# A change to a kernel

A Trainium2 kernel in Tile. Each change is traced through the code before it is run; then its result is given, and at the end why.

## The inputs

From the reference program:

~~~python
kernel_name = 'mk_flamingo_gated_d1_seqx_r4_0f3247'
~~~

The reference program's inputs, by name, type and shape:

~~~text
x: float32 [16, 112, 256]
ctx_768: float32 [16, 375, 192]
mask_BxS2_bf1: bool [16, 375]
g_xattn: float32 [1]
g_ffn: float32 [1]
L0_xattn_Wq: float32 [256, 256]
L0_xattn_Wk: float32 [192, 256]
L0_xattn_Wv: float32 [192, 256]
L0_xattn_Wo: float32 [256, 256]
L0_ffn_router_w: float32 [8, 256]
L0_ffn_gate_w: float32 [8, 256, 512]
L0_ffn_gate_b: float32 [8, 512]
L0_ffn_up_w: float32 [8, 256, 512]
L0_ffn_up_b: float32 [8, 512]
L0_ffn_down_w: float32 [8, 512, 256]
L0_ffn_down_b: float32 [8, 256]
~~~

## The kernel

This version passes the check below. Parts that the changes do not touch are left out, as marked.

~~~python
from contextlib import ExitStack
import concourse.bass as bass
import concourse.tile as tile
from concourse import mybir
from concourse.masks import make_identity
from concourse._compat import with_exitstack
F32 = mybir.dt.float32
I32 = mybir.dt.int32
AF = mybir.ActivationFunctionType
ALU = mybir.AluOpType
AX = mybir.AxisListType
PSUM = bass.MemoryType.PSUM
def merge(*lists):
    order = [
        ((i + 0.5) / len(steps), n, i) for n, steps in enumerate(lists) for i in range(len(steps))
    ]
    for _, n, i in sorted(order):
        lists[n][i]()
@with_exitstack
def kernel_body(
    ctx: ExitStack,
    tc: tile.TileContext,
# ... lines 23 to 26 left out
    g_ffn: bass.AP,
    wq: bass.AP,
    wk: bass.AP,
    wv: bass.AP,
# ... lines 31 to 39 left out
):
    nc = tc.nc
    B, N, D = x.shape
    C, M = ctxT.shape[1], ctxT.shape[2]
    H, HD = 16, 16
    E, _, F = gate_w.shape
    KD = D // 128
    CW = C - 128
    NG = H // 4
    R_MAX, R_MASK = HD, HD + 1
    KC = 125
    NKC = M // KC
    NF = F // 128
    T = B * N
    TOP = 2
    BLK = 128
    CAP = T
    NBLK = TOP * T // BLK + E - 1
    BMAX = CAP // BLK
    FIRST = B - 5
    NA = -(-(TOP * FIRST * N - E * (BLK - 1)) // BLK)
    NB = NBLK - NA
    MAIN = NB - 3
    SURE = -(-(TOP * T - E * (BLK - 1)) // BLK) - NA
    WB = 2 * F + D
    EPS = 1e-5
    BIG = 1e30
    PE, SP = mybir.EngineType.PE, mybir.EngineType.SP
    DVE, ACT = mybir.EngineType.DVE, mybir.EngineType.Activation
    POOL = mybir.EngineType.Pool
    const = ctx.enter_context(tc.tile_pool(name="const", bufs=1))
    small = ctx.enter_context(tc.tile_pool(name="small", bufs=2))
    wpool = ctx.enter_context(tc.tile_pool(name="w", bufs=1))
    dram = ctx.enter_context(tc.tile_pool(name="dram", bufs=1, space=bass.MemoryType.DRAM))
    normed = dram.tile([T, D], F32, name="normed", tag="normed")
    routed = dram.tile([E * CAP, 2], F32, name="routed", tag="routed")
    total = dram.tile([T + BLK, D], F32, name="total", tag="total")
    bias_d = dram.tile([E, WB], F32, name="bias_d", tag="bias_d")
    wg = wpool.tile([128, E, KD, F], F32, name="wg", tag="wg")
    wu = wpool.tile([128, E, KD, F], F32, name="wu", tag="wu")
    wd = wpool.tile([128, E, NF, D], F32, name="wd", tag="wd")
    def load_w(e):
        return [
            lambda: nc.scalar.dma_start(
                out=wg[:, e], in_=gate_w[e].rearrange("(k p) f -> p k f", p=128)
            ),
            lambda: nc.scalar.dma_start(
                out=wu[:, e], in_=up_w[e].rearrange("(k p) f -> p k f", p=128)
            ),
            lambda: nc.scalar.dma_start(
                out=wd[:, e], in_=down_w[e].rearrange("(k p) d -> p k d", p=128)
            ),
        ]
    ident = const.tile([128, 128], F32)
    make_identity(nc, ident)
    mhalf = const.tile([128, 1], F32)
    nc.gpsimd.memset(mhalf, -0.5)
    tiny = const.tile([128, 1], F32)
    nc.gpsimd.memset(tiny, 1e-9)
    rwT = const.tile([128, KD, E], F32)
    ones = const.tile([128, 128], F32)
    nc.gpsimd.memset(ones, 1.0)
    ahead = const.tile([N, N], F32)
    nc.gpsimd.affine_select(
        out=ahead, in_=ones[:N, :N], compare_op=ALU.is_gt, fill=0.0, base=0,
        pattern=[[1, N]], channel_multiplier=-1,
    )
    region = const.tile([128, E], F32)
    for e in range(E):
        nc.gpsimd.memset(region[:, e : e + 1], float(e * CAP))
    number_i = const.tile([N, B], I32)
    nc.gpsimd.iota(number_i, pattern=[[N, B]], base=0, channel_multiplier=1)
    number = const.tile([N, B], F32)
    nc.gpsimd.tensor_copy(number, number_i)
    lane_i = const.tile([128, 1], I32)
    nc.gpsimd.iota(lane_i, pattern=[[0, 1]], base=0, channel_multiplier=1)
    lane = const.tile([128, 1], F32)
    nc.gpsimd.tensor_copy(lane, lane_i)
    index_i = const.tile([128, NBLK], I32)
    nc.gpsimd.iota(index_i, pattern=[[1, NBLK]], base=0, channel_multiplier=0)
    index = const.tile([128, NBLK], F32)
    nc.gpsimd.tensor_copy(index, index_i)
    upto = const.tile([128, E, E], F32)
    nc.gpsimd.affine_select(
        out=upto, in_=ones[:, : E * E].rearrange("p (e i) -> p e i", i=E),
        compare_op=ALU.is_ge, fill=0.0, base=0, pattern=[[1, E], [-1, E]], channel_multiplier=0,
    )
    clear = const.tile([128, D], F32)
    nc.gpsimd.memset(clear, 0.0)
    counts = [const.tile([N, E], F32, name=f"counts{i}") for i in range(2)]
    nc.gpsimd.memset(counts[0], 0.0)
    with tc.tile_pool(name="lconst", bufs=1) as lc, tc.tile_pool(
        name="l2", bufs=2
    ) as l2, tc.tile_pool(name="pt", bufs=3) as ptp, tc.tile_pool(
        name="ps_s", bufs=2, space=PSUM
    ) as ps_s, tc.tile_pool(name="ps_m", bufs=3, space=PSUM) as ps_m, tc.tile_pool(
        name="ps_o", bufs=1, space=PSUM
    ) as ps_o, tc.manual_schedule(engines={PE, SP, DVE, ACT}), ExitStack() as room:
        ac = room.enter_context(tc.tile_pool(name="aconst", bufs=1))
        a2 = room.enter_context(tc.tile_pool(name="a2", bufs=2))
        ctx_tiles, xas, xss = {}, {}, {}
        def load_wide(tile, rows):
            nc.sync.dma_start(out=tile[:, 0, :], in_=rows[:128])
            for i in range(2):
                nc.sync.dma_start(out=tile[i * CW : (i + 1) * CW, 1, :], in_=rows[128:])
        def load_ctx(b):
            c = a2.tile([128, 2, M], F32, name=f"c_{b}", tag="c", bufs=3)
            load_wide(c, ctxT[b])
            ctx_tiles[b] = c
        def load_xa(b, q=nc.sync):
            xas[b] = a2.tile([N, D], F32, name=f"xa_{b}", tag="xa", bufs=3)
            q.dma_start(out=xas[b], in_=x[b])
        def load_xs(b):
            xss[b] = l2.tile([N, D], F32, name=f"xs_{b}", tag="xs", bufs=3)
            nc.sync.dma_start(out=xss[b], in_=x[b])
        mu = ac.tile([B, M], mybir.dt.uint8)
        nc.sync.dma_start(out=mu, in_=mask)
        load_xa(0, nc.scalar)
        load_ctx(0)
        stage_q = ac.tile([128, KD, D], F32, name="stage_q")
        nc.scalar.dma_start(out=stage_q, in_=wq.rearrange("(k p) d -> p k d", p=128))
        wk_sb = ac.tile([128, 2, D], F32)
        load_wide(wk_sb, wk)
        load_xa(1, nc.scalar)
        load_ctx(1)
        wv_sb = ac.tile([128, 2, D], F32)
        load_wide(wv_sb, wv)
        load_xa(2, nc.scalar)
        gates = const.tile([128, 2], F32)
        wo_sb = lc.tile([128, KD, D], F32)
        stage_b = ac.tile([128, 2, E * NF], F32, name="stage_b")
        def load_more():
            nc.sync.dma_start(out=gates[:, 0:1], in_=g_xattn.partition_broadcast(128))
            nc.sync.dma_start(out=gates[:, 1:2], in_=g_ffn.partition_broadcast(128))
            nc.sync.dma_start(out=wo_sb, in_=wo.rearrange("(k p) d -> p k d", p=128))
            nc.sync.dma_start(out=rwT, in_=routerT.rearrange("(k p) e -> p k e", p=128))
            nc.sync.dma_start(out=stage_b[:, 0, :], in_=gate_bT)
            nc.sync.dma_start(out=stage_b[:, 1, :], in_=up_bT)
            nc.sync.dma_start(out=bias_d[:, 2 * F :], in_=down_b)
            nc.sync.dma_start(out=total[T : T + BLK], in_=clear)
            nc.sync.dma_start(
                out=routed.rearrange("(p r) w -> p (r w)", p=128),
                in_=clear[:, : E * CAP * 2 // 128],
            )
        wqp = ac.tile([128, KD * H, 32], F32)
        nc.gpsimd.memset(wqp, 0.0)
        nc.gpsimd.tensor_copy(
            wqp[:, :, 0:HD], stage_q.rearrange("p k (h d) -> p (k h) d", d=HD)
        )
        id4 = ident.rearrange("p (r d) -> p r d", d=32)
        row_max = ac.tile([128, 1], F32)
        nc.vector.reduce_sum(row_max, id4[:, :, R_MAX], axis=AX.X)
        row_mask = ac.tile([128, 1], F32)
        nc.vector.reduce_sum(row_mask, id4[:, :, R_MASK], axis=AX.X)
        k_sb = [
            (lc if i == (B - 1) % 3 else ac).tile([128, NG, M], F32, name=f"k{i}")
            for i in range(3)
        ]
        v_sb = [
            (lc if i == (B - 1) % 2 else ac).tile([KC, NKC, H // 2, 3, HD], F32, name=f"v{i}")
            for i in range(2)
        ]
        mt = ac.tile([N, NG, 4, 32], F32)
        def set_keys(i):
            nc.scalar.copy(
                k_sb[i].rearrange("p g m -> p (g m)"), row_max.to_broadcast([128, NG * M])
            )
        set_keys(0)
        scrap = lc.tile([1, 1], F32)
        iota_e = lc.tile([N, E], F32)
        valid = ac.tile([B, 1], F32)
        nc.vector.reduce_max(valid, mu, axis=AX.X)
        valid_b = ac.tile([B, 128], F32)
        nc.vector.tensor_copy(valid_b, valid.to_broadcast([B, 128]))
        low = ac.tile([B, 1], F32)
        nc.vector.tensor_scalar(low, valid, BIG, None, ALU.mult)
        vps = ps_m.tile([128, 512], F32, name="vps", tag="m")
        nc.tensor.transpose(vps[:, :B], valid_b, ident[:B, :B])
        q_scale = ac.tile([128, B], F32)
        mb = ac.tile([B, M], F32)
        tg = const.tile([128, 2], F32)
        def bias_rows():
            for i in range(2):
                bps = ps_m.tile([128, 512], F32, name=f"bps{i}", tag="m")
                nc.tensor.transpose(bps[: E * NF, :128], stage_b[:, i, :], ident)
                bsb = small.tile([E * NF, 128], F32, name=f"bsb{i}", tag=f"bsb{i}", bufs=1)
                nc.scalar.copy(bsb, bps[: E * NF, :128])
                nc.sync.dma_start(
                    out=bias_d[:, i * F : (i + 1) * F].rearrange("e (k p) -> e k p", p=128),
                    in_=bsb,
                )
        st = [{} for _ in range(B)]
        pairs = [{} for _ in range(B // 2)]
        def apart(ins, b, what):
            if b >= FIRST:
                tc.declare_no_dep(ins.ins, group=what + "_first", reason="rows of others")
                tc.add_to_no_dep_group(what + "_late", ins.ins)
        def first(ins, j, what):
            if j < NA:
                tc.declare_no_dep(ins.ins, group=what + "_late", reason="rows of others")
                tc.add_to_no_dep_group(what + "_first", ins.ins)
        def ln_stats(s, src):
            stats = small.tile([N, nc.vector.BN_STATS_DIM], F32, name="stats", tag="stats")
            nc.vector.bn_stats(stats, src)
            s["mv"] = small.tile([N, nc.vector.BN_AGGR_DIM], F32, name="mv", tag="mv", bufs=4)
            nc.vector.bn_aggr(s["mv"], stats)
            ve = small.tile([N, 1], F32, name="ve", tag="ve")
            nc.vector.tensor_scalar_add(ve, s["mv"][:, 1:2], EPS)
            s["rstd"] = small.tile([N, 1], F32, name="rstd", tag="rstd", bufs=4)
            nc.gpsimd.tensor_tensor(s["rstd"], ve, mhalf[:N], ALU.pow)
        def ln_apply(s, src, dst):
            nc.vector.tensor_scalar(
                dst, src, s["mv"][:, 0:1], s["rstd"], ALU.subtract, ALU.mult
            )
        def norm_a(b):
            ln_stats(st[b], xas[b])
        def norm_b(b):
            st[b]["xn"] = a2.tile([N, D], F32, name=f"xn_{b}", tag="xn")
            ln_apply(st[b], xas[b], st[b]["xn"])
        def turn_x(b):
            pr = pairs[b // 2]
            if b % 2 == 0:
                pr["xnT"] = a2.tile([128, KD, 2, N], F32, name=f"xnT_{b}", tag="xnT")
            ps = ps_m.tile([128, 512], F32, name=f"xt_{b}", tag="m")
            for k in range(KD):
                nc.tensor.transpose(
                    ps[:, k * N : (k + 1) * N],
                    st[b]["xn"][:, k * 128 : (k + 1) * 128],
                    ident[:N, :N],
                )
            nc.scalar.activation(
                pr["xnT"][:, :, b % 2, :],
                ps[:, : KD * N].rearrange("p (k n) -> p k n", n=N),
                AF.Copy,
                scale=q_scale[:, b : b + 1],
            )
        def queries(b):
            pr, u = pairs[b // 2], b % 2
            if u == 0:
                pr["q1"] = a2.tile([128, NG, 2 * N], F32, name=f"q1_{b}", tag="q1")
            ps = ps_m.tile([128, 512], F32, name=f"q_{b}", tag="m")
            for j in range(2):
                g = 2 * u + j
                for k in range(KD):
                    nc.tensor.matmul(
                        ps[:, j * 2 * N : (j + 1) * 2 * N],
                        lhsT=wqp[:, k * H + 4 * g : k * H + 4 * g + 4, :],
                        rhs=pr["xnT"][:, k],
                        start=(k == 0),
                        stop=(k == KD - 1),
                    )
            nc.vector.tensor_scalar(
                pr["q1"][:, 2 * u : 2 * u + 2, :],
                ps[:, : 4 * N].rearrange("p (j n) -> p j n", j=2),
                row_mask,
                None,
                ALU.add,
            )
        def masks(b):
            for r in range(4):
                row = 32 * r + R_MASK
                nc.sync.dma_start(
                    out=k_sb[b % 3][row : row + 1],
                    in_=mb[b : b + 1].unsqueeze(1).to_broadcast([1, NG, M]),
                )
        def keys(b, j):
            c = ctx_tiles[b]
            if j == 0:
                st[b]["kc"] = a2.tile([128, 2, M], F32, name=f"kc_{b}", tag="kc", bufs=1)
            ps = st[b]["kp", j] = ps_m.tile([128, 512], F32, name=f"kp_{b}_{j}", tag="m")
            nc.tensor.matmul(
                ps[:, :M], lhsT=wk_sb[:, 0, j * 128 : (j + 1) * 128], rhs=c[:, 0, :],
                start=True, stop=False,
            )
        def keys_end(b):
            c = ctx_tiles[b]
            for j in range(2):
                rows = slice(j * CW, (j + 1) * CW)
                nc.tensor.matmul(
                    st[b]["kp", j][:, :M],
                    lhsT=wk_sb[rows, 1, j * 128 : (j + 1) * 128],
                    rhs=c[rows, 1, :],
                    start=False, stop=True,
                )
            for j in range(2):
                keys_out(b, j)
        def keys_out(b, j):
            ps = st[b]["kp", j]
            nc.scalar.copy(st[b]["kc"][:, j, :], ps[:, :M])
            if j == 1:
                kt, kc = k_sb[b % 3], st[b]["kc"]
                for r in range(4):
                    for gh in range(2):
                        q = nc.scalar if b == 0 and gh else nc.sync
                        q.dma_start(
                            out=kt[32 * r : 32 * r + HD, gh : NG : 2, :],
                            in_=kc[64 * gh + 16 * r : 64 * gh + 16 * r + HD],
                        )
        def values(b, chunks):
            ct = ctx_tiles[b]
            pss = []
            for c in chunks:
                ps = ps_m.tile([128, 512], F32, name=f"vp_{b}_{c}", tag="m")
                pss.append(ps)
                nc.tensor.matmul(
                    ps[:KC, :D], lhsT=ct[:, 0, c * KC : (c + 1) * KC], rhs=wv_sb[:, 0, :],
                    start=True, stop=False,
                )
            for i, (c, ps) in enumerate(zip(chunks, pss)):
                rows = slice(i * CW, (i + 1) * CW)
                nc.tensor.matmul(
                    ps[:KC, :D],
                    lhsT=ct[rows, 1, c * KC : (c + 1) * KC],
# ... lines 353 to 355 left out
            for c, ps in zip(chunks, pss):
                nc.scalar.copy(
                    v_sb[b % 2][:, c, :, 0:3:2, :],
                    ps[:KC, :D].rearrange("p (h t d) -> p h t d", t=2, d=HD),
                )
        def maxima(b, u):
            g, rp = divmod(u, 2)
            q1, kt = pairs[b // 2]["q1"], k_sb[b % 3]
            ps = ps_s.tile([128, 2, 512], F32, name=f"s_{b}_{u}", tag="s")
            def head(j):
                rows = slice(32 * (2 * rp + j), 32 * (2 * rp + j) + 32)
                nc.tensor.matmul(
                    ps[:N, j, :M],
                    lhsT=q1[rows, g, (b % 2) * N : (b % 2 + 1) * N],
                    rhs=kt[rows, g, :],
                    start=True,
                    stop=True,
                )
            def empty():
                nc.vector.reduce_max(
                    mt[:, g, 2 * rp : 2 * rp + 2, R_MAX], ps[:N, :, :M], axis=AX.X
                )
            return [lambda j=j: head(j) for j in range(2)], empty
        def q_less_max(b):
            ps = ps_m.tile([128, 512], F32, name=f"mt_{b}", tag="m")
            for g in range(NG):
                nc.tensor.transpose(
                    ps[:, g * N : (g + 1) * N],
                    mt[:, g].rearrange("p r d -> p (r d)"),
                    ident[:N, :N],
                )
            st[b]["q2"] = l2.tile([128, NG, N], F32, name=f"q2_{b}", tag="q2")
            nc.vector.tensor_tensor(
                st[b]["q2"],
                pairs[b // 2]["q1"][:, :, (b % 2) * N : (b % 2 + 1) * N],
                ps[:, : NG * N].rearrange("p (g n) -> p g n", n=N),
                ALU.subtract,
            )
        def scores(b, u):
            c, rp = divmod(u, 2)
            q2, kt = st[b]["q2"], k_sb[b % 3]
            ps = ps_s.tile([128, 2, 512], F32, name=f"st_{b}_{u}", tag="s")
            def group(g):
                for j in range(2):
                    rows = slice(32 * (2 * rp + j), 32 * (2 * rp + j) + 32)
                    nc.tensor.matmul(
                        ps[:KC, j, g * N : (g + 1) * N],
                        lhsT=kt[rows, g, c * KC : (c + 1) * KC],
                        rhs=q2[rows, g, :],
                        start=True,
                        stop=True,
                    )
            def empty():
                pt = st[b][u] = ptp.tile([KC, 2, NG * N], F32, name=f"pt_{b}_{u}", tag="pt")
                nc.scalar.activation(pt, ps[:KC, :, : NG * N], AF.Exp)
            return [lambda g=g: group(g) for g in range(NG)], empty
        def both(i, first, second):
            units = [
                what(i + shift, u) for what, shift, u in (first, second) if 0 <= i + shift < B
            ]
            merge(*(steps for steps, _ in units))
            for _, empty in units:
                empty()
        def weighted(b, c):
            if c == 0:
                st[b]["o"] = ps_o.tile([128, 512], F32, name=f"o_{b}", tag="o")
            o, vt = st[b]["o"], v_sb[b % 2]
            for g in range(NG):
                for r in range(4):
                    rp, j = divmod(r, 2)
                    nc.tensor.matmul(
                        o[32 * r : 32 * r + 32, g * N : (g + 1) * N],
                        lhsT=vt[:, c, 2 * g + rp, j : j + 2, :].rearrange("p t d -> p (t d)"),
                        rhs=st[b][2 * c + rp][:, j, g * N : (g + 1) * N],
                        start=(c == 0 and g == 0),
                        stop=(c == NKC - 1),
                        skip_group_check=True,
                    )
            if c == NKC - 1:
                st[b]["osb"] = l2.tile([128, NG * N], F32, name=f"osb_{b}", tag="osb", bufs=1)
                nc.scalar.copy(st[b]["osb"], o[:, : NG * N])
        def turn_o(b):
            s = st[b]
            ps = ps_m.tile([128, 512], F32, name=f"ot_{b}", tag="m")
            for g in range(NG):
                nc.tensor.transpose(
                    ps[:N, g * 128 : (g + 1) * 128], s["osb"][:, g * N : (g + 1) * N], ident
                )
            o4 = ps[:N, :].rearrange("p (h t d) -> p h t d", t=4, d=HD)
            rd = small.tile([N, H // 2, 2], F32, name="rd", tag="rd")
            nc.vector.reciprocal(rd, o4[:, :, 1:3, 0])
            s["on"] = l2.tile([N, H // 2, 2, HD], F32, name=f"on_{b}", tag="on", bufs=1)
            nc.vector.tensor_tensor(
                s["on"],
                o4[:, :, 0:4:3, :],
                rd.unsqueeze(3).to_broadcast([N, H // 2, 2, HD]),
                ALU.mult,
            )
        def turn_on(b):
            s = st[b]
            ps = ps_m.tile([128, 512], F32, name=f"ont_{b}", tag="m")
            on = s["on"].rearrange("p h t d -> p (h t d)")
            for k in range(KD):
                nc.tensor.transpose(
                    ps[:, k * N : (k + 1) * N], on[:, k * 128 : (k + 1) * 128], ident[:N, :N]
                )
            s["onT"] = l2.tile([128, KD * N], F32, name=f"onT_{b}", tag="onT", bufs=1)
            nc.scalar.copy(s["onT"], ps[:, : KD * N])
        def project(b):
            s, xb = st[b], xss[b]
            ps = ps_m.tile([128, 512], F32, name=f"pr_{b}", tag="m")
            for k in range(KD):
                nc.tensor.matmul(
                    ps[:N, :D],
                    lhsT=s["onT"][:, k * N : (k + 1) * N],
                    rhs=wo_sb[:, k, :],
                    start=(k == 0),
                    stop=(k == KD - 1),
                )
            nc.vector.scalar_tensor_tensor(
                xb, ps[:N, :D], tg[:N, 0:1], xb, ALU.mult, ALU.add
            )
            nc.sync.dma_start(out=total[b * N : (b + 1) * N], in_=xb)
            ln_stats(s, xb)
        def norm2(b):
            s = st[b]
            s["row"] = l2.tile([N, D], F32, name=f"row_{b}", tag="row")
            ln_apply(s, xss[b], s["row"])
            nc.sync.dma_start(out=normed[b * N : (b + 1) * N], in_=s["row"])
            s["ent"] = small.tile([N, TOP, 2], F32, name=f"ent_{b}", tag="ent", bufs=3)
            nc.gpsimd.tensor_copy(
                s["ent"][:, :, 0], number[:, b : b + 1].to_broadcast([N, TOP])
            )
        def turn_x2(b):
            s = st[b]
            ps = ps_m.tile([128, 512], F32, name=f"x2t_{b}", tag="m")
            for k in range(KD):
                nc.tensor.transpose(
                    ps[:, k * N : (k + 1) * N],
                    s["row"][:, k * 128 : (k + 1) * 128],
                    ident[:N, :N],
                )
            s["x2"] = l2.tile([128, KD * N], F32, name=f"x2_{b}", tag="x2", bufs=1)
            nc.scalar.copy(s["x2"], ps[:, : KD * N])
        def logits(b):
            s = st[b]
            lp = ps_m.tile([128, 512], F32, name=f"lg_{b}", tag="m")
            for k in range(KD):
                nc.tensor.matmul(
                    lp[:N, :E], lhsT=s["x2"][:, k * N : (k + 1) * N], rhs=rwT[:, k, :],
                    start=(k == 0), stop=(k == KD - 1),
                )
            mx = small.tile([N, 1], F32, name="mx", tag="mx")
            nc.vector.reduce_max(mx, lp[:N, :E], axis=AX.X)
            ex = small.tile([N, E], F32, name="ex", tag="ex")
            nc.vector.tensor_scalar(ex, lp[:N, :E], mx, None, ALU.subtract)
            s["exp_in"] = ex
        def logits_exp(b):
            s = st[b]
            s["ex"] = small.tile([N, E], F32, name="exx", tag="exx")
            nc.scalar.activation(s["ex"], s["exp_in"], AF.Exp)
        def choose(b):
            s = st[b]
            sm = small.tile([N, 1], F32, name="sm", tag="sm")
            nc.vector.reduce_sum(sm, s["ex"], axis=AX.X)
            nc.vector.reciprocal(sm, sm)
            pr = small.tile([N, E], F32, name="pr", tag="pr")
            nc.vector.tensor_scalar(pr, s["ex"], sm, None, ALU.mult)
            top = small.tile([N, 8], F32, name="top", tag="top")
            nc.vector.max(top, pr)
            which = small.tile([N, 8], mybir.dt.uint32, name="which", tag="which")
            nc.vector.max_index(which, top, pr)
            tot = small.tile([N, 1], F32, name="tot", tag="tot")
            nc.vector.scalar_tensor_tensor(
                tot, top[:, 0:1], top[:, 1:2], tiny[:N], ALU.add, ALU.add
            )
            nc.vector.reciprocal(tot, tot)
# ... lines 533 to 535 left out
            own = small.tile([N, TOP], F32, name="own", tag="own")
            nc.vector.tensor_copy(own, which[:, 0:TOP])
            s["ch"] = small.tile([N, TOP, E], F32, name="ch", tag="ch")
            nc.vector.tensor_tensor(
                s["ch"],
                iota_e.unsqueeze(1).to_broadcast([N, TOP, E]),
                own.unsqueeze(2).to_broadcast([N, TOP, E]),
                ALU.is_equal,
            )
            s["sel"] = small.tile([N, E], F32, name="sel", tag="sel")
            nc.vector.tensor_tensor(s["sel"], s["ch"][:, 0], s["ch"][:, 1], ALU.add)
        def place(b):
            s = st[b]
            pos = ps_m.tile([128, 512], F32, name=f"pos_{b}", tag="m")
            nc.tensor.matmul(pos[:N, :E], lhsT=ahead, rhs=s["sel"], start=True, stop=False)
            nc.tensor.matmul(
                pos[:N, :E], lhsT=ones[:N, :N], rhs=counts[b % 2], start=False, stop=True
            )
            nc.vector.tensor_tensor(counts[(b + 1) % 2], counts[b % 2], s["sel"], ALU.add)
            at = small.tile([N, E], F32, name="at", tag="at")
            nc.vector.tensor_tensor(at, pos[:N, :E], region[:N], ALU.add)
            both = small.tile([N, TOP, E], F32, name="both", tag="both")
            nc.vector.tensor_tensor(
                both, s["ch"], at.unsqueeze(1).to_broadcast([N, TOP, E]), ALU.mult
            )
            picked = small.tile([N, TOP], F32, name="picked", tag="picked")
            nc.vector.reduce_sum(picked, both, axis=AX.X)
            slot = small.tile([N, TOP], I32, name="slot", tag="slot")
            nc.vector.tensor_copy(slot, picked)
            for k in range(TOP):
                if b >= FIRST:
                    nc.gpsimd.memset(scrap, 0.0)
                ins = nc.gpsimd.indirect_dma_start(
                    out=routed,
                    out_offset=bass.IndirectOffsetOnAxis(slot[:, k : k + 1], 0),
                    in_=s["ent"][:, k, :],
                    in_offset=None,
                )
                tc.declare_no_dep(
# ... lines 575 to 581 left out
        def fetch(i):
            if 0 <= i + 2 < B and i + 2 > 1:
                load_ctx(i + 2)
            if 0 < i + 1 < B:
                masks(i + 1)
            if 2 < i + 6 < B:
                load_xa(i + 6)
            if 0 <= i - 1 < B:
                load_xs(i - 1)
            if i >= 1:
                for _ in range(2):
                    if bulk:
                        bulk.pop(0)()
        def tm(t, m):
            return both, (scores, -1, t), (maxima, 0, m)
        order = [
            (keys, 1, 0), (q_less_max, -1), (keys, 1, 1), (choose, -4), (queries, 2),
            (norm_a, 5), (keys_end, 1),
            tm(0, 1), (turn_o, -2), (turn_x2, -3), (turn_x, 4),
            tm(1, 0), (turn_on, -2), (place, -4), (norm_b, 5), (values, 0, (0, 1)),
            tm(2, 3), (weighted, -1, 0), (logits, -3), (logits_exp, -3),
            tm(3, 2), (project, -2),
            tm(4, 5), (weighted, -1, 1), (norm2, -2),
            tm(5, 4), (values, 0, (2,)),
            (both, (maxima, 0, 6), (maxima, 0, 7)), (weighted, -1, 2),
        ]
        norm_a(0)
        nc.vector.tensor_scalar_mul(q_scale, vps[:, :B], HD**-0.5)
        norm_a(1)
        norm_b(0)
        norm_b(1)
        nc.vector.tensor_scalar(mb, mu, 1.0, low, ALU.subtract, ALU.mult)
        masks(0)
        for b in range(3, 5):
            load_xa(b)
        turn_x(0)
        turn_x(1)
        keys(0, 0)
        keys(0, 1)
        keys_end(0)
        norm_a(2)
        norm_b(2)
        norm_a(3)
        nc.gpsimd.memset(mt, 0.0)
        norm_b(3)
        for i in range(2):
            nc.gpsimd.memset(v_sb[i], 1.0)
        nc.gpsimd.tensor_copy(iota_e, index[:N, :E])
        load_xa(5)
        set_keys(1)
        queries(0)
        queries(1)
        fetch(0)
        keys(1, 0)
        keys(1, 1)
        keys_end(1)
        set_keys(2)
        load_more()
        first_order = [
            (both, (maxima, 0, 0), (maxima, 0, 1)), (values, 0, (0, 1)), (norm_a, 4),
            (both, (maxima, 0, 2), (maxima, 0, 3)), (turn_x, 2),
            (both, (maxima, 0, 4), (maxima, 0, 5)), (turn_x, 3), (values, 0, (2,)), (norm_b, 4),
            (both, (maxima, 0, 6), (maxima, 0, 7)), (queries, 2), (turn_x, 4), (norm_a, 5),
            (norm_b, 5),
        ]
        plan = {}
        def row_counts():
            ps = ps_m.tile([128, 512], F32, name="cps", tag="m")
            nc.tensor.matmul(
                ps[:, :E], lhsT=ones[:N, :], rhs=counts[plan["n"] % 2], start=True, stop=True
            )
            return ps[:, :E]
        def sums_of(rows, factor, out, name):
            sums = lc.tile([128, E, E], F32, name=name)
            nc.vector.scalar_tensor_tensor(
                sums, upto, factor, rows.unsqueeze(1).to_broadcast([128, E, E]),
                ALU.mult, ALU.mult,
            )
            nc.vector.reduce_sum(out, sums, axis=AX.X)
        def whole_blocks(nb, count, most, name):
            more = lc.tile([128, E, most], F32, name=name)
            full = [128, E, most]
            nc.vector.scalar_tensor_tensor(
                more,
                index[:, 1 : most + 1].unsqueeze(1).to_broadcast(full),
                float(BLK),
                count.unsqueeze(2).to_broadcast(full),
                ALU.mult,
                ALU.is_le,
            )
            nc.vector.reduce_sum(nb, more, axis=AX.X)
        first_a = lc.tile([128, NA], I32)
        expert_a = lc.tile([128, NA], I32)
        base_a = lc.tile([128, E], F32)
        taken = lc.tile([128, E], F32)
        behind = lc.tile([128, E], F32)
        nb_a = lc.tile([128, E], F32)
        end_a = lc.tile([128, E], F32)
        begin_a = lc.tile([128, E], F32)
        past_a = lc.tile([128, NA, E], F32)
        own_a = lc.tile([128, NA, E], F32)
        at_a = lc.tile([128, NA], F32)
        def plan_first():
            full = [128, NA, E]
            pa = {}
            def rows():
                plan["n"] = FIRST
                pa["count"] = row_counts()
            return [
# ... lines 691 to 694 left out
                lambda: nc.vector.tensor_tensor(
                    past_a,
                    end_a.unsqueeze(1).to_broadcast(full),
                    index[:, :NA].unsqueeze(2).to_broadcast(full),
                    ALU.is_le,
                ),
                lambda: nc.vector.reduce_sum(at_a, past_a, axis=AX.X),
                lambda: nc.vector.tensor_scalar(expert_a, at_a, float(E - 1), None, ALU.min),
                lambda: nc.vector.scalar_tensor_tensor(
                    base_a, begin_a, -float(BLK), region, ALU.mult, ALU.add
                ),
                lambda: nc.vector.tensor_scalar(
                    own_a[:, :, 0:1], past_a[:, :, 0:1], -1.0, 1.0, ALU.mult, ALU.add
                ),
                lambda: nc.vector.tensor_tensor(
                    own_a[:, :, 1:E], past_a[:, :, 0 : E - 1], past_a[:, :, 1:E], ALU.subtract
                ),
                lambda: nc.vector.tensor_tensor(
                    own_a, own_a, base_a.unsqueeze(1).to_broadcast(full), ALU.mult
                ),
                lambda: nc.vector.reduce_sum(at_a, own_a, axis=AX.X),
                lambda: nc.vector.scalar_tensor_tensor(
                    first_a, index[:, :NA], float(BLK), at_a, ALU.mult, ALU.add
                ),
            ]
        def plan_taken():
            nc.vector.tensor_scalar(behind, begin_a, float(NA), None, ALU.min)
            nc.vector.scalar_tensor_tensor(
                taken, end_a, float(NA), behind, ALU.min, ALU.subtract
            )
            nc.vector.scalar_tensor_tensor(
                behind, taken, float(BLK), region, ALU.mult, ALU.add
            )
        bs = [{} for _ in range(NBLK)]
        ents = lc.tile([BLK, NBLK, 2], F32, name="ents")
        toks = lc.tile([BLK, NBLK], I32, name="toks")
        LEAD = 4
        columns = {"a": (first_a, expert_a)}
        def of_block(j):
            return ("a", j) if j < NA else ("b", j - NA)
        def load_list(j):
            which, n = of_block(j)
            at = nc.values_load(
                columns[which][0][0:1, n : n + 1],
                engines=[SP], min_val=0, max_val=E * CAP - BLK,
            )
            first(
                nc.sync.dma_start(out=ents[:, j, :], in_=routed[bass.ds(at, BLK), :]), j, "lists"
            )
        def tokens(j, n):
            nc.vector.tensor_copy(toks[:, j : j + n], ents[:, j : j + n, 0])
        def gather(j):
            bs[j]["x"] = ptp.tile([BLK, D], F32, name=f"x_{j}", tag="x", bufs=LEAD + 1)
            nc.gpsimd.indirect_dma_start(
                out=bs[j]["x"],
                out_offset=None,
                in_=normed[: FIRST * N] if j < NA else normed,
                in_offset=bass.IndirectOffsetOnAxis(toks[:, j : j + 1], 0),
            )
        plan_steps = []
        for i in range(B):
# ... lines 756 to 762 left out
            if i == B - 1:
                for j in range(NA):
                    load_list(j)
            for what, *args in order if i else first_order:
                if what is both:
                    both(i, *args)
                elif 0 <= i + args[0] < B:
                    what(i + args[0], *args[1:])
                if what is place and i + args[0] == FIRST - 1:
                    plan_steps = plan_first()
                    plan_steps.pop(0)()
                elif what is both:
                    for step in plan_steps[:4]:
                        step()
                    plan_steps = plan_steps[4:]
                    groups += 1
                    if i == B - 1 and groups == 5:
                        tokens(0, NA)
                        for j in range(LEAD):
                            gather(j)
        q_less_max(B - 1)
        room.close()
        rp = room.enter_context(tc.tile_pool(name="rows", bufs=3))
        hp = room.enter_context(tc.tile_pool(name="h", bufs=2))
        room.enter_context(tc.manual_schedule(engines={POOL}))
        def load_bias(j):
            which, n = of_block(j)
            ex = nc.values_load(
                columns[which][1][0:1, n : n + 1], engines=[SP], min_val=0, max_val=E - 1
            )
            bs[j]["b"] = rp.tile([BLK, WB], F32, name=f"b_{j}", tag="b", bufs=4)
            nc.sync.dma_start(
                out=bs[j]["b"],
                in_=bias_d[bass.ds(ex, 1)].partition_broadcast(BLK).rearrange("p o w -> p (o w)"),
            )
        pp = room.enter_context(tc.tile_pool(name="plan", bufs=1))
        E2 = 2 * E
        def column(name, n=1, d=None, dtype=F32):
            return pp.tile([128, n] if d is None else [128, n, d], dtype, name=name)
# ... lines 802 to 809 left out
        where, at, left, expert, here, aside = (
            column(n, NB) for n in ("where", "at", "left", "expert", "here", "aside")
        )
# ... lines 813 to 815 left out
        tos = pp.tile([BLK, MAIN - SURE], I32, name="tos")
        aimed = column("aimed", MAIN - SURE)
        V = nc.vector
        def by_column(t):
            return t.unsqueeze(1).to_broadcast([128, NB, E2])
        def by_part(t):
            return t.unsqueeze(2).to_broadcast([128, NB, E2])
        def plan_lanes():
            V.tensor_scalar(spare, lane, float(T), None, ALU.add)
            V.tensor_scalar(spare_n, spare, -1.0, None, ALU.mult)
            V.tensor_scalar(sizes[:, E:], region, 0.0, float(BLK), ALU.mult, ALU.add)
        def plan_rest():
            def rows():
                plan["n"] = B
                V.tensor_copy(count, row_counts())
            def experts():
                parts = [128, NB, 2, E]
                V.tensor_tensor(
                    work.rearrange("p n (h e) -> p n h e", e=E),
                    own.rearrange("p n (h e) -> p n h e", e=E),
                    index[:, :E].unsqueeze(1).unsqueeze(1).to_broadcast(parts),
                    ALU.mult,
                )
            return [
# ... lines 840 to 842 left out
                lambda: V.scalar_tensor_tensor(
                    rest, whole_n, -float(BLK), count, ALU.mult, ALU.add
                ),
                lambda: V.tensor_scalar(sized[:, :E], rest, 0.0, None, ALU.is_gt),
                lambda: sums_of(sized[:, :E], 1.0, ends[:, :E], "sums_r"),
                lambda: sums_of(sized[:, E:], 1.0, ends[:, E:], "sums_w"),
                lambda: V.tensor_scalar(
                    ends[:, E:], ends[:, E:], ends[:, E - 1 : E], None, ALU.add
                ),
                lambda: V.tensor_tensor(begins, ends, sized, ALU.subtract),
                lambda: V.tensor_scalar(over, ends[:, E2 - 1 :], -float(MAIN), None, ALU.add),
                lambda: V.tensor_scalar(back, over, 0.0, None, ALU.min),
                lambda: V.tensor_scalar(where, index[:, :NB], back, None, ALU.add),
# ... lines 856 to 880 left out
        def targets(j, n):
            tokens(j, n)
            n = min(n, NA + MAIN - SURE - j)
            if n > 0:
                m = slice(j - NA, j - NA + n)
                V.tensor_tensor(aimed[:, m], ents[:, j : j + n, 0], here[:, m], ALU.mult)
                V.tensor_tensor(tos[:, m], aimed[:, m], aside[:, m], ALU.add)
        def turn(j):
            s = bs[j]
            ps = ps_m.tile([128, 512], F32, name=f"bx_{j}", tag="m")
            for k in range(KD):
                nc.tensor.transpose(
                    ps[:, k * BLK : (k + 1) * BLK], s["x"][:, k * 128 : (k + 1) * 128], ident
                )
            s["xT"] = rp.tile([128, KD, BLK], F32, name=f"xT_{j}", tag="xT")
            nc.scalar.copy(s["xT"].rearrange("p k n -> p (k n)"), ps[:, : KD * BLK])
        def gate(j):
            s = bs[j]
            which, n = of_block(j)
            s["e"] = nc.values_load(
                columns[which][1][0:1, n : n + 1], engines=[PE], min_val=0, max_val=E - 1
            )
            s["ps"] = ps_s.tile([128, 2, 512], F32, name=f"gu_{j}", tag="s")
            product(j, 0, wg)
        def product(j, i, w):
            s = bs[j]
            for k in range(KD):
                nc.tensor.matmul(
                    s["ps"][:, i, :F],
                    lhsT=s["xT"][:, k, :],
                    rhs=w[:, bass.ds(s["e"], 1), k, :].rearrange("p o f -> p (o f)"),
                    start=(k == 0),
                    stop=(k == KD - 1),
                )
        def up(j):
            product(j, 1, wu)
            gated(j)
            upped(j)
        def with_bias(j, i):
            s = bs[j]
            nc.vector.tensor_tensor(
                s["gu"][:, i], s["ps"][:, i, :F], s["b"][:, i * F : (i + 1) * F], ALU.add
            )
        def gated(j):
            s = bs[j]
            s["gu"] = hp.tile([BLK, 2, F], F32, name=f"gu_{j}", tag="gu")
            with_bias(j, 0)
            s["sg"] = hp.tile([BLK, F], F32, name=f"sg_{j}", tag="sg")
            nc.scalar.activation(s["sg"], s["gu"][:, 0], AF.Tanh, scale=0.5)
        def upped(j):
            s = bs[j]
            with_bias(j, 1)
            gu, sg = s["gu"], s["sg"]
            nc.vector.scalar_tensor_tensor(sg, sg, 1.0, gu[:, 0], ALU.add, ALU.mult)
            s["h"] = hp.tile([BLK, F], F32, name=f"h_{j}", tag="h")
            nc.vector.tensor_tensor(s["h"], sg, gu[:, 1], ALU.mult)
            s["pb"] = hp.tile([BLK, D], F32, name=f"pb_{j}", tag="pb", bufs=3)
            nc.scalar.activation(
                s["pb"], s["b"][:, 2 * F :], AF.Copy, scale=ents[:, j, 1:2]
            )
        def turn_h(j):
            s = bs[j]
            ps = ps_m.tile([128, 512], F32, name=f"ht_{j}", tag="m")
            for f in range(NF):
                nc.tensor.transpose(
                    ps[:, f * BLK : (f + 1) * BLK], s["h"][:, f * 128 : (f + 1) * 128], ident
                )
            s["hT"] = hp.tile([128, NF, BLK], F32, name=f"hT_{j}", tag="hT")
            nc.scalar.activation(
                s["hT"].rearrange("p k n -> p (k n)"), ps[:, : NF * BLK], AF.Copy, scale=0.5
            )
        def down(j):
            s = bs[j]
            pd = ps_m.tile([128, 512], F32, name=f"pd_{j}", tag="m")
# ... lines 955 to 962 left out
            y = hp.tile([BLK, D], F32, name=f"y_{j}", tag="y", bufs=4)
# ... lines 964 to 984 left out
        FULL, LAST = NA + MAIN - SURE, NA + MAIN
# ... lines 986 to 1001 left out
            def begin(j=j):
                gate(j)
                turn(j + 1)
            pieces += [begin, lambda j=j: up(j), lambda j=j: others(j)]
        def ending():
            j = LAST - 1
            gate(j)
            gated(j)
            down(j - 2)
            turn_h(j - 1)
            product(j, 1, wu)
            upped(j)
            down(j - 1)
            turn_h(j)
            down(j)
        pieces.append(ending)
        def blocks(n):
            for _ in range(n):
                pieces.pop(0)()
        def exps(u):
            for step in (unit := scores(B - 1, u))[0]:
                step()
            unit[1]()
# ... lines 1025 to 1111 left out
def kernel(**inputs):
# ... lines 1113 to 1115 left out
    def bias_rows(a):
        e, f = a.shape
        return a.reshape(e * f // 128, 128).T
# ... lines 1119 to 1139 left out
    for name, v in given.items():
        v = np.ascontiguousarray(v)
        arrays[f"in_{name}_dram"] = v
        args.append(
            nc.dram_tensor(
# ... lines 1145 to 1147 left out
    args.append(nc.dram_tensor("out_dram", a["x"].shape, F32, kind="ExternalOutput").ap())
# ... lines 1149 to 1153 left out
~~~

## The check

Each version is built for the chip and then run in the instruction-level simulator with its race detector on. The run must end, and the outputs must be finite and agree with the reference within bounds. A version can fail by a data race, a semaphore race, a deadlock, NaN or inf, wrong values, a read of memory that it has not written, or a refusal by the build. The simulator fills memory that was never written with NaN and refuses most reads of bytes that still belong to an earlier tile. Tile gives a tile its slot at its first write; tiles of one tag take their slots in the order in which the code first writes them, while other ready work may be reordered; a deadlock over slots is found when the kernel is built.

## Change 1, to the kernel above

~~~diff
--- before.py
+++ after.py
@@ -156,8 +156,8 @@
         nc.sync.dma_start(out=mu, in_=mask)
         load_xa(0, nc.scalar)
         load_ctx(0)
-        stage_q = ac.tile([128, KD, D], F32, name="stage_q")
-        nc.scalar.dma_start(out=stage_q, in_=wq.rearrange("(k p) d -> p k d", p=128))
+        wq_sb = ac.tile([128, KD, D], F32)
+        nc.scalar.dma_start(out=wq_sb, in_=wq.rearrange("(k p) d -> p k d", p=128))
         wk_sb = ac.tile([128, 2, D], F32)
         load_wide(wk_sb, wk)
         load_xa(1, nc.scalar)
@@ -181,11 +181,6 @@
                 out=routed.rearrange("(p r) w -> p (r w)", p=128),
                 in_=clear[:, : E * CAP * 2 // 128],
             )
-        wqp = ac.tile([128, KD * H, 32], F32)
-        nc.gpsimd.memset(wqp, 0.0)
-        nc.gpsimd.tensor_copy(
-            wqp[:, :, 0:HD], stage_q.rearrange("p k (h d) -> p (k h) d", d=HD)
-        )
         id4 = ident.rearrange("p (r d) -> p r d", d=32)
         row_max = ac.tile([128, 1], F32)
         nc.vector.reduce_sum(row_max, id4[:, :, R_MAX], axis=AX.X)
@@ -199,10 +194,15 @@
             (lc if i == (B - 1) % 2 else ac).tile([KC, NKC, H // 2, 3, HD], F32, name=f"v{i}")
             for i in range(2)
         ]
+        q_sb = [ac.tile([128, NG, 2 * N], F32, name=f"q{i}") for i in range(2)]
         mt = ac.tile([N, NG, 4, 32], F32)
         def set_keys(i):
             nc.scalar.copy(
                 k_sb[i].rearrange("p g m -> p (g m)"), row_max.to_broadcast([128, NG * M])
+            )
+        def set_queries(i):
+            nc.vector.tensor_copy(
+                q_sb[i].rearrange("p g n -> p (g n)"), row_mask.to_broadcast([128, NG * 2 * N])
             )
         set_keys(0)
         scrap = lc.tile([1, 1], F32)
@@ -275,26 +275,27 @@
             )
         def queries(b):
             pr, u = pairs[b // 2], b % 2
-            if u == 0:
-                pr["q1"] = a2.tile([128, NG, 2 * N], F32, name=f"q1_{b}", tag="q1")
             ps = ps_m.tile([128, 512], F32, name=f"q_{b}", tag="m")
-            for j in range(2):
-                g = 2 * u + j
-                for k in range(KD):
-                    nc.tensor.matmul(
-                        ps[:, j * 2 * N : (j + 1) * 2 * N],
-                        lhsT=wqp[:, k * H + 4 * g : k * H + 4 * g + 4, :],
-                        rhs=pr["xnT"][:, k],
-                        start=(k == 0),
-                        stop=(k == KD - 1),
+            for k in range(KD):
+                nc.tensor.matmul(
+                    ps[:, : 2 * N],
+                    lhsT=wq_sb[:, k, u * 128 : (u + 1) * 128],
+                    rhs=pr["xnT"][:, k],
+                    start=(k == 0),
+                    stop=(k == KD - 1),
+                )
+            st[b]["qc"] = a2.tile([128, 2 * N], F32, name=f"qc_{b}", tag="qc")
+            nc.vector.tensor_copy(st[b]["qc"], ps[:, : 2 * N])
+        def spread_queries(b):
+            u, qc = b % 2, st[b]["qc"]
+            q1 = pairs[b // 2]["q1"] = q_sb[b // 2 % 2]
+            for r in range(4):
+                for gh in range(2):
+                    q = nc.scalar if b < 2 and gh else nc.sync
+                    q.dma_start(
+                        out=q1[32 * r : 32 * r + HD, 2 * u + gh, :],
+                        in_=qc[64 * gh + 16 * r : 64 * gh + 16 * r + HD],
                     )
-            nc.vector.tensor_scalar(
-                pr["q1"][:, 2 * u : 2 * u + 2, :],
-                ps[:, : 4 * N].rearrange("p (j n) -> p j n", j=2),
-                row_mask,
-                None,
-                ALU.add,
-            )
         def masks(b):
             for r in range(4):
                 row = 32 * r + R_MASK
@@ -595,14 +596,14 @@
         def tm(t, m):
             return both, (scores, -1, t), (maxima, 0, m)
         order = [
-            (keys, 1, 0), (q_less_max, -1), (keys, 1, 1), (choose, -4), (queries, 2),
-            (norm_a, 5), (keys_end, 1),
-            tm(0, 1), (turn_o, -2), (turn_x2, -3), (turn_x, 4),
-            tm(1, 0), (turn_on, -2), (place, -4), (norm_b, 5), (values, 0, (0, 1)),
+            (queries, 2), (keys, 1, 0), (q_less_max, -1), (keys, 1, 1), (spread_queries, 2),
+            (choose, -4), (norm_a, 5), (keys_end, 1),
+            tm(0, 1), (turn_o, -2), (values, 0, (2,)),
+            tm(1, 0), (turn_x2, -3), (turn_on, -2), (place, -4), (turn_x, 4), (norm_b, 5),
             tm(2, 3), (weighted, -1, 0), (logits, -3), (logits_exp, -3),
             tm(3, 2), (project, -2),
             tm(4, 5), (weighted, -1, 1), (norm2, -2),
-            tm(5, 4), (values, 0, (2,)),
+            tm(5, 4), (values, 0, (0, 1)),
             (both, (maxima, 0, 6), (maxima, 0, 7)), (weighted, -1, 2),
         ]
         norm_a(0)
@@ -610,6 +611,7 @@
         norm_a(1)
         norm_b(0)
         norm_b(1)
+        set_queries(0)
         nc.vector.tensor_scalar(mb, mu, 1.0, low, ALU.subtract, ALU.mult)
         masks(0)
         for b in range(3, 5):
@@ -629,19 +631,22 @@
         nc.gpsimd.tensor_copy(iota_e, index[:N, :E])
         load_xa(5)
         set_keys(1)
-        queries(0)
-        queries(1)
+        for b in range(2):
+            queries(b)
+            spread_queries(b)
         fetch(0)
         keys(1, 0)
         keys(1, 1)
         keys_end(1)
         set_keys(2)
+        set_queries(1)
         load_more()
         first_order = [
             (both, (maxima, 0, 0), (maxima, 0, 1)), (values, 0, (0, 1)), (norm_a, 4),
             (both, (maxima, 0, 2), (maxima, 0, 3)), (turn_x, 2),
             (both, (maxima, 0, 4), (maxima, 0, 5)), (turn_x, 3), (values, 0, (2,)), (norm_b, 4),
-            (both, (maxima, 0, 6), (maxima, 0, 7)), (queries, 2), (turn_x, 4), (norm_a, 5),
+            (both, (maxima, 0, 6), (maxima, 0, 7)), (queries, 2), (spread_queries, 2),
+            (turn_x, 4), (norm_a, 5),
             (norm_b, 5),
         ]
         plan = {}
~~~

### Trace

1. Hunks in order.
 - `stage_q` becomes `wq_sb`, the same `[128, KD, D]` tile in `ac`, same scalar DMA.
 - The padded weight `wqp` goes, with its two gpsimd writes.
 - Two tiles `q_sb[i]`, `[128, NG, 2*N]`, join `ac`; `set_queries` fills one from `row_mask`.
 - `queries` loses tag `q1`, does one accumulation group per call and writes a new `qc` tile in `a2` (two slots). `spread_queries` moves it by eight DMAs into `q_sb`.
 - `order` is rearranged: `queries`, `values`, `turn_x2`, `turn_x`, `place` relative to the `tm` groups.
 - The prologue gains `set_queries(0)`, `spread_queries(0)`, `spread_queries(1)`, `set_queries(1)`; `first_order` gains `(spread_queries, 2)`.

2. Does the new layout put each head where the old one did? Old lhsT was `wqp[:, k*H+4g : k*H+4g+4, :]`: head `4g+r`, component d, at output row 32r+d, group g. New lhsT is `wq_sb[:, k, u*128:(u+1)*128]`, heads 8u to 8u+7. With g = 2u+gh, head 4g+r has local number 4gh+r, so its output row is 64gh+16r+d. The DMA takes `qc[64*gh+16*r : ...+HD]` to `q1[32*r : 32*r+HD, 2*u+gh, :]`. For u=1, gh=1, r=3: head 15, qc rows 112..127, to rows 96..111 of group 3. The old placement was the same. Each side is `[16, 2N]`, and partitions come from dim 0 on both, as the Trainium skill's SBUF page requires.

3. Who writes the remaining rows of each 32-row group? The scores read all 32: `q1[rows, g, ...]` with 32-row slices. Formerly zero padding plus `row_mask` on the evacuation gave row 17 = 1 and rows 16 and 18..31 = 0. Now `set_queries` writes the whole tile from `row_mask.to_broadcast([128, NG * 2 * N])`; `row_mask` is the sum of `id4[:, :, R_MASK]`, thus 1 where p mod 32 is 17 and 0 elsewhere. The spread overwrites only rows 0..15 of each group, so rows 16..31 survive every reuse. `q2` is a separate tile, so the subtraction of maxima never dirties `q_sb`. No row is unwritten.

4. Are the fills ahead of the first spreads? `set_queries(0)` precedes `spread_queries(0)` and `(1)`, both of which target `q_sb[0]` (0//2%2 and 1//2%2 are 0). `set_queries(1)` stands after `set_keys(2)`, before `load_more()`, and the first spread into `q_sb[1]` is `spread_queries(2)` in `first_order`. The overlap of a Vector write and a later DMA write is a tracked dependency through the tile, so the DMA waits for the fill. `row_mask` is computed before both.

5. Can a two-buffer `q_sb` be overwritten while still needed? At trip i the spread is for b=i+2.
 - i=0: writes `q_sb[1]`; maxima(0) reads `q_sb[0]`.
 - i=1: spread(3) writes groups 2,3 of `q_sb[1]`; q_less_max(0) and maxima(1) read `q_sb[0]`.
 - i=2: spread(4) writes `q_sb[0]`. Its last readers are maxima(1), issued in trip 1, and q_less_max(1), issued earlier in trip 2: `(q_less_max, -1)` comes before `(spread_queries, 2)`. Maxima(2) reads `q_sb[1]`.
 - i=3: spread(5) writes `q_sb[0]`, q_less_max(2) reads `q_sb[1]`.
 The even trip is the tight one, and the program position puts the last reader first, so the write-after-read is tracked in the right direction.
 - Last trips: spreads stop at b=B-1 in trip B-3. q_less_max(B-1) runs before `room.close()`, which frees `ac`; later scores read `q2` in `l2`.

6. Is `pairs[...]["q1"]` set before use? maxima(b) reads it in trip b; spread(b) sets it in trip b-2, or in the prologue for 0 and 1. Both halves of pair 1 (spread 2 and 3, trips 0 and 1) exist before maxima(2) in trip 2. Every spread of a pair names the same tile.

7. `queries` now opens the trip: is `xnT` complete? It reads both members of the pair. In trip 2, queries(4) needs turn_x(4), from `first_order`, and turn_x(5), from trip 1 where `(turn_x, 4)` now follows `tm(1, 0)`. In trip 0, turn_x(2) and turn_x(3) come before `(queries, 2)`. The prologue has turn_x(0), turn_x(1). Slots of `xnT` are two: turn_x(6) in trip 2 takes pair 1's slot after queries(3) of trip 1. `xn` also has two: trip 1 runs turn_x(5), then norm_b(6), and xn(4) was read in trip 0. Nothing needs a later release.

8. PSUM pool `ps_m`, three slots. Trip start: q, kp0, mt, kp1, then keys_end. kp1 needs a fourth slot. q is released by the Vector copy to `qc`, mt by the subtraction; both stand before kp1 in program order. The copy needs a `qc` slot, whose previous holder b-2 was read by the spread DMAs of trip i-2. So each wait points backwards. After `tm(0, 1)`: ot, one vp; after `tm(1, 0)`: x2t, ont, pos, then xt; after `tm(5, 4)`: two vp tiles with nothing kept. Each is drained by an earlier Vector or Scalar instruction, so no cycle closes under in-order engines.
 In trip B-2 `row_counts` takes a tile at `place`; what follows before the next `both` is turn_x and norm_b, both out of range. The first plan steps reading it are left out, but the pressure there is lower than before, when two values tiles followed.

9. `values` swapped: chunk 2 early, chunks 0 and 1 late. Both write `v_sb[i%2]`, whereas weighted(i-1) reads the other buffer. Weighted(i-2), the last reader of `v_sb[i%2]`, finished issue in trip i-1. Chunks 0..2 are all written in trip i, before weighted(i) in trip i+1. Context tile i is held until the end of trip i; load_ctx(i+2) takes a third slot, that of i-1. The body of `values` is partly left out, but its arguments are the same pairs as before.

10. `turn_x2`(-3) moves one group later: it reads `row` from norm2 in the previous trip, and `logits` still follows it; `x2` with one slot is written after logits of the previous trip. `choose` still precedes `place`. The plan steps: `place` remains after `tm(1, 0)`, with five `both` groups after it, so room for twenty steps as before. `groups == 5` in trip B-1 counts the same groups.

11. Legality and space. The matmul output is `ps[:, :2*N]`, 128 partitions, within a bank since the old code used 4N there; the Vector copy is fp32 from PSUM to SBUF. Group order k=0 start, last k stop, with one group per tile. In `ac`/`a2`, 4096 bytes of `wqp` leave and the two `q1` slots are replaced by two `q_sb`; `qc` adds 16N bytes, at most 2048 for N up to 128. Space shrinks. The scalar-queue DMAs for b<2 carry no cast or accumulate; HWDGE is allowed.

12. Weighing. The riskiest new access is the spread into `q_sb[0]` in an even trip, closed by `(q_less_max, -1)` standing ahead of `(spread_queries, 2)`. Rows 16..31 are closed by `set_queries`. No fault was met, so the forecast is a pass; the remaining doubt lies in left-out lines.

Verdict before the run: it passes the check (chance of passing: 90 in 100).

### Result

The version passed the check. It also gave the right result on a Trainium2 chip.

## Why change 1 passed

A near version deadlocked:

~~~text
DeadlockException: Deadlock detected!
Tile ent_3_1731 (needed by I-1732, InstTensorCopy from kernel.py::486) is waiting for a slot of tag 'ent' of pool 'small' (bufs=3); all of that tag's slots are held by ent_0_850, ent_1_1125, ent_2_1429.
Tile q1_4_662 (needed by I-668, InstTensorScalarPtr from kernel.py::291) is waiting for a slot of tag 'q1' of pool 'a2' (bufs=2); all of that tag's slots are held by q1_0_280, q1_2_406.
Tile kp_3_1_679 (needed by I-680, InstMatmult from kernel.py::310) is waiting for a slot of tag 'm' of pool 'ps_m' (bufs=3); all of that tag's slots are held by kp_3_0_670, mt_1_672, q_4_663.
[cut]
~~~

From that version to this one (the hunks that bear on the fault; 6 others are left out):

~~~diff
--- before.py
+++ after.py
@@ -200,8 +195,13 @@
             for i in range(2)
         ]
+        q_sb = [ac.tile([128, NG, 2 * N], F32, name=f"q{i}") for i in range(2)]
         mt = ac.tile([N, NG, 4, 32], F32)
         def set_keys(i):
             nc.scalar.copy(
                 k_sb[i].rearrange("p g m -> p (g m)"), row_max.to_broadcast([128, NG * M])
+            )
+        def set_queries(i):
+            nc.vector.tensor_copy(
+                q_sb[i].rearrange("p g n -> p (g n)"), row_mask.to_broadcast([128, NG * 2 * N])
             )
         set_keys(0)
@@ -276,24 +276,25 @@
         def queries(b):
             pr, u = pairs[b // 2], b % 2
-            if u == 0:
-                pr["q1"] = a2.tile([128, NG, 2 * N], F32, name=f"q1_{b}", tag="q1")
             ps = ps_m.tile([128, 512], F32, name=f"q_{b}", tag="m")
-            for j in range(2):
-                g = 2 * u + j
-                for k in range(KD):
-                    nc.tensor.matmul(
-                        ps[:, j * 2 * N : (j + 1) * 2 * N],
-                        lhsT=wqp[:, k * H + 4 * g : k * H + 4 * g + 4, :],
-                        rhs=pr["xnT"][:, k],
-                        start=(k == 0),
-                        stop=(k == KD - 1),
+            for k in range(KD):
+                nc.tensor.matmul(
+                    ps[:, : 2 * N],
+                    lhsT=wq_sb[:, k, u * 128 : (u + 1) * 128],
+                    rhs=pr["xnT"][:, k],
+                    start=(k == 0),
+                    stop=(k == KD - 1),
+                )
+            st[b]["qc"] = a2.tile([128, 2 * N], F32, name=f"qc_{b}", tag="qc")
+            nc.vector.tensor_copy(st[b]["qc"], ps[:, : 2 * N])
+        def spread_queries(b):
+            u, qc = b % 2, st[b]["qc"]
+            q1 = pairs[b // 2]["q1"] = q_sb[b // 2 % 2]
+            for r in range(4):
+                for gh in range(2):
+                    q = nc.scalar if b < 2 and gh else nc.sync
+                    q.dma_start(
+                        out=q1[32 * r : 32 * r + HD, 2 * u + gh, :],
+                        in_=qc[64 * gh + 16 * r : 64 * gh + 16 * r + HD],
                     )
-            nc.vector.tensor_scalar(
-                pr["q1"][:, 2 * u : 2 * u + 2, :],
-                ps[:, : 4 * N].rearrange("p (j n) -> p j n", j=2),
-                row_mask,
-                None,
-                ALU.add,
-            )
         def masks(b):
             for r in range(4):
@@ -596,6 +597,6 @@
             return both, (scores, -1, t), (maxima, 0, m)
         order = [
-            (queries, 2), (keys, 1, 0), (q_less_max, -1), (keys, 1, 1), (choose, -4),
-            (norm_a, 5), (keys_end, 1),
+            (queries, 2), (keys, 1, 0), (q_less_max, -1), (keys, 1, 1), (spread_queries, 2),
+            (choose, -4), (norm_a, 5), (keys_end, 1),
             tm(0, 1), (turn_o, -2), (values, 0, (2,)),
             tm(1, 0), (turn_x2, -3), (turn_on, -2), (place, -4), (turn_x, 4), (norm_b, 5),
~~~

The place that could most easily break is trip 2, where b=4 reuses the query buffer of pair 0. The last reader of that buffer is `q_less_max(1)`, which subtracts from `pairs[b // 2]["q1"]` in the same trip.

In the near version `(queries, 2)` already stood ahead of `(q_less_max, -1)`, and `queries(4)` evacuated into a new tile of tag `q1`. The message shows q1_4, needed by I-668, waiting while q1_0 and q1_2 hold both slots. The subtraction that would free q1_0 comes later on the Vector engine, whose order is fixed by `tc.manual_schedule(engines={PE, SP, DVE, ACT})`. Hence q_4 and mt_1 keep their `ps_m` slots and kp_3_1 cannot start. The ent_3 wait is likely a consequence.

This version keeps the early matmuls but evacuates into `qc`, whose holder b-2 was spread two trips before. The overwrite of the old queries moves to `(spread_queries, 2)`, after `(q_less_max, -1)`, and targets the persistent `q_sb[b // 2 % 2]`, so the write waits only on readers ahead of it in the code.

Rows 16 to 31 of each group come from `set_queries` and are never overwritten.

The rule, from the code and the message: on an engine with fixed order, a first write must not wait for a slot that a later instruction of that engine frees.

The trace in hindsight. The forecast was right. Step 5 decided it, by placing `(q_less_max, -1)` ahead of `(spread_queries, 2)`; step 8 closed the wait that appears in the near message, with q, kp0, mt and the fourth tile kp1.

Step 1 is false in listing "`queries`" and "`place` relative to the `tm` groups": `queries` was and is before `tm(0, 1)`, and `place` was and is between `tm(1, 0)` and `tm(2, 3)`; step 10 has `place` right. The other numbers recount: 4096 bytes for `wqp`, 16N for `qc`, five groups and room for twenty steps.

Step 9 rested partly on the left-out part of `values`, and the plan steps in step 8 on left-out lines. The pass settles both for the simulator, and the chip run gave the right result as well.

To carry over. When a producer is moved earlier in a fixed engine order, check that its evacuation does not need a slot whose last reader now comes later on the same engine. If the write is split off into a later step, check that this step follows that reader and that a one-time fill covers the rows it skips.
